# Group-norm statistics across partitions moved from TensorE matmuls to VectorE 32×32 transposes, with the step counts and set-up changed to match

A Trainium2 kernel in raw Bass, reviewed for correctness before it was run.

## The reference

~~~python
import numpy as np
import jax
import jax.numpy as jnp
def _softmax(x, axis=-1):
    return jax.nn.softmax(x, axis=axis)
def _gelu(x):
    return jax.nn.gelu(x, approximate=True)
def _silu(x):
    return jax.nn.silu(x)
def _sigmoid(x):
    return jax.nn.sigmoid(x)
def _layernorm(x, axis=-1, eps=1e-05):
    m = jnp.mean(x, axis=axis, keepdims=True)
    v = jnp.var(x, axis=axis, keepdims=True)
    return (x - m) / jnp.sqrt(v + eps)
def _scatter_add(tgt, idx, src, axis=0):
    return tgt.at[idx].add(src)
def _segment_sum(src, seg, n):
    return jax.ops.segment_sum(src, seg, n)
kernel_name = 'mk_conv_preact_d1_conv_nchw768_r2_e411df'
def setup_inputs(seed: int=0):
    np.random.seed(seed)
    _w = jnp.asarray
    def _rec_inputs():
        import jax
        import jax.numpy as jnp
        _gk = jax.random.key(seed)
        x = -0.0002221 + 1 * jax.random.normal(jax.random.fold_in(_gk, 1), (32, 384, 32, 32), jnp.float32)
        return x
    x = _rec_inputs()
    def _L0_conv_setup():
        import jax, jax.numpy as jnp
        import numpy as np
        DIM = 384
        HEADS = 12
        B, C, H, W = (32, DIM, 32, 32)
        key = jax.random.key(seed)
        k1, k2, k3, k4 = jax.random.split(key, 4)
        x = jax.random.normal(k1, (B, C, H, W), dtype=jnp.float32)
        scale = 1.0 / np.sqrt(DIM)
        qkv_w = jax.random.normal(k2, (DIM, DIM), dtype=jnp.float32) * scale
        temp = jnp.ones((HEADS, 1), dtype=jnp.float32)
        out_w = jax.random.normal(k3, (DIM, DIM), dtype=jnp.float32) * scale
        out_b = jax.random.normal(k4, (DIM,), dtype=jnp.float32) * 0.01
        return {'x': x, 'qkv_w': qkv_w, 'temp': temp, 'out_w': out_w, 'out_b': out_b}
    _L0_conv_all = _L0_conv_setup()
    _L0_conv_in = {k: v for k, v in _L0_conv_all.items() if k in ('qkv_w', 'temp', 'out_w', 'out_b')}
    del _L0_conv_all
    return {'x': x, 'L0_conv_qkv_w': _L0_conv_in['qkv_w'], 'L0_conv_temp': _L0_conv_in['temp'], 'L0_conv_out_w': _L0_conv_in['out_w'], 'L0_conv_out_b': _L0_conv_in['out_b']}
def reference(x, L0_conv_qkv_w, L0_conv_temp, L0_conv_out_w, L0_conv_out_b):
    import jax
    import jax.numpy as jnp
    def _L0_conv_ref(x, qkv_w, temp, out_w, out_b):
        import jax, jax.numpy as jnp
        import numpy as np
        DIM = 384
        HEADS = 12
        B, C, H, W = (32, DIM, 32, 32)
        b, c, hh, ww = x.shape
        n = hh * ww
        d = c // HEADS
        xt = x.reshape(b, c, n).transpose(0, 2, 1)
        w = jnp.einsum('bnc,oc->bno', xt, qkv_w).reshape(b, n, HEADS, d).transpose(0, 2, 1, 3)
        norm = jnp.sqrt(jnp.sum(w * w, axis=-2, keepdims=True))
        w_normed = w / jnp.maximum(norm, 1e-12)
        s = jnp.sum(w_normed * w_normed, axis=-1)
        Pi = jax.nn.softmax(s * temp[None, :, :], axis=1)
        Pi_n = Pi / (jnp.sum(Pi, axis=-1, keepdims=True) + 1e-08)
        dots = jnp.einsum('bhn,bhnd->bhd', Pi_n, w * w)[:, :, None, :]
        attn = 1.0 / (1.0 + dots)
        out = -(w * Pi[..., None]) * attn
        out = out.transpose(0, 2, 1, 3).reshape(b, n, c)
        out = jnp.einsum('bnc,oc->bno', out, out_w) + out_b
        return out.transpose(0, 2, 1).reshape(b, c, hh, ww)
    def _gn(v, G=32, eps=1e-05):
        B_, C_, H_, W_ = v.shape
        g = v.reshape(B_, G, C_ // G, H_, W_)
        m = jnp.mean(g, axis=(2, 3, 4), keepdims=True)
        s = jnp.var(g, axis=(2, 3, 4), keepdims=True)
        return ((g - m) / jnp.sqrt(s + eps)).reshape(v.shape)
    def _ln_c(v, eps=1e-06):
        m = jnp.mean(v, axis=1, keepdims=True)
        s = jnp.var(v, axis=1, keepdims=True)
        return (v - m) / jnp.sqrt(s + eps)
    def _ln_t(v, eps=1e-05):
        m = jnp.mean(v, axis=-1, keepdims=True)
        s = jnp.var(v, axis=-1, keepdims=True)
        return (v - m) / jnp.sqrt(s + eps)
    def _to_tokens(v):
        B_, C_, H_, W_ = v.shape
        return v.reshape(B_, C_, H_ * W_).transpose(0, 2, 1)
    def _from_tokens(t, like):
        B_, C_, H_, W_ = like.shape
        return t.transpose(0, 2, 1).reshape(B_, C_, H_, W_)
    x = x + _L0_conv_ref(_gn(x), L0_conv_qkv_w, L0_conv_temp, L0_conv_out_w, L0_conv_out_b)
    return x
_drawn_inputs = setup_inputs
def setup_inputs(seed=0):
    import zlib
    import numpy as np
    out = dict(_drawn_inputs(seed))
    spreads = {'L0_conv_temp': (1.0, 0.6)}
    factors = {'L0_conv_out_b': 6.263}
    for name, (base, spread) in spreads.items():
        noise = np.random.default_rng([zlib.crc32(name.encode()), seed]).standard_normal(out[name].shape)
        drawn = base * np.exp(spread * noise) if base else spread * noise
        out[name] = jnp.asarray(drawn.astype(out[name].dtype))
    for name, factor in factors.items():
        out[name] = (out[name] * factor).astype(out[name].dtype)
    return out
~~~

## The kernel before

This version passed the check below.

~~~python
from contextlib import ExitStack
import concourse.bass as bass
from concourse import mybir
ALU = mybir.AluOpType
ACT = mybir.ActivationFunctionType
F32 = mybir.dt.float32
F32R = mybir.dt.float32r
I32 = mybir.dt.int32
AX_X = mybir.AxisListType.X
P = 128
GROUPS = 32
GN_EPS = 1e-5
NORM_FLOOR = 1e-12
SUM_FLOOR = 1e-8
SLOTS = 4
BANK = 512
QUAD = 32
RSQRT_SEED = 0x5F3759DF
NEWTON = 3
GN_MEASURED, GN_AGGREGATED, GN_SPREAD, GN_STEPS = 1, 2, 5, 9 + 3 * NEWTON
HEADSUM_STEPS = 4
SM_SHIFTED, SM_PI, SM_PI_SUM, SM_STEPS = 3, 6, 7, 11
U_STEPS = 4
class Image:
    def __init__(self, number, slot):
        self.number, self.slot = number, slot % SLOTS
    def __add__(self, n):
        return Image(self.number + n, self.slot + n)
    def __sub__(self, n):
        return self + -n
    def follows(self, n):
        return not isinstance(self.number, int) or self.number >= n
    def counts(self, each, more=0):
        return self.number * each + more
    def of(self, dram):
        known = isinstance(self.number, int)
        return dram[self.number] if known else dram[bass.ds(self.number, 1)].squeeze(0)
FIRST = Image(0, 0)
def conv_attention(nc, x, qkv_w, temp, out_w, out_b, y):
    B, C, H, W = x.shape
    N = H * W
    HEADS = temp.shape[0]
    D = C // HEADS
    T = C // P
    HPT = P // D
    HALVES = N // BANK
    BLOCKS = N // P
    QUADS = P // QUAD
    PER_GROUP = C // GROUPS // T
    assert D == QUAD and T * P == C and HALVES * BANK == N and PER_GROUP * GROUPS == P
    x_img = x.rearrange("b (p t) h w -> b p (t h w)", t=T)
    y_img = y.rearrange("b (p t) h w -> b p (t h w)", t=T)
    with ExitStack() as ctx:
        def sb(name, shape, dt=F32):
            return ctx.enter_context(nc.sbuf_tensor(name, shape, dt))
        def pb(name, shape):
            return ctx.enter_context(nc.psum_tensor(name, shape, F32))
        def sem(name):
            return ctx.enter_context(nc.semaphore(name))
        X = sb("X", [P, SLOTS, T * N])
        XN = sb("XN", [P, T, N])
        XH = sb("XH", [P, T, N], F32R)
        XL = sb("XL", [P, T, N], F32R)
        WV = sb("WV", [P, 2, T, N])
        WS = sb("WS", [P, 2, T, N])
        UH = sb("UH", [P, T, N], F32R)
        UL = sb("UL", [P, T, N], F32R)
        W1H = sb("W1H", [P, T, C], F32R)
        W1L = sb("W1L", [P, T, C], F32R)
        W2H = sb("W2H", [P, T, C], F32R)
        W2L = sb("W2L", [P, T, C], F32R)
        identity = sb("identity", [P, P])
        group_mean = sb("group_mean", [P, P])
        head_mask = sb("head_mask", [P, T, QUAD])
        ones = sb("ones", [P, P])
        temp_row = sb("temp_row", [1, HEADS])
        temp_o = sb("temp_o", [P, T])
        bias = sb("bias", [P, T])
        stats = sb("stats", [P, T * HALVES, 6])
        part_mv = sb("part_mv", [P, 2])
        wait_cell = sb("wait_cell", [P, 1])
        gmean = sb("gmean", [P, 1])
        dmean = sb("dmean", [P, 1])
        spread = sb("spread", [P, 1])
        gvar = sb("gvar", [P, 1])
        seed = sb("seed", [P, 1])
        root = sb("root", [P, 1])
        root_t = sb("root_t", [P, 2])
        rstd = sb("rstd", [P, 2])
        shift = sb("shift", [P, 2])
        sumsq = sb("sumsq", [P, T])
        inv = sb("inv", [P, 3, T])
        headsum = sb("headsum", [P, T, QUAD])
        ST = sb("ST", [P, BLOCKS, QUAD])
        smax = sb("smax", [P, BLOCKS])
        SE = sb("SE", [P, BLOCKS, HEADS])
        EX = sb("EX", [P, BLOCKS, HEADS])
        ssum = sb("ssum", [P, BLOCKS])
        srec = sb("srec", [P, BLOCKS])
        PI = sb("PI", [P, HEADS, BLOCKS])
        pi_sum = sb("pi_sum", [P, HEADS])
        PIT = sb("PIT", [HEADS * BLOCKS, P])
        PIB = sb("PIB", [P, T, N])
        pick = sb("pick", [P, T, HEADS])
        pi_tot = sb("pi_tot", [P, 3, T])
        dots = sb("dots", [P, 3, T])
        pi_dram = nc.dram_tensor("pi", [HEADS, N], F32).ap()
        acc = pb("acc", [P, T, N])
        scores = pb("scores", [P, BANK])
        turned_pi = scores[0:HEADS * BLOCKS, N // QUADS:N // QUADS + P]
        small = pb("small", [P, BANK])
        gn_ps = small[:, 0:2]
        tot_ps = small[:, 16:16 + HEADS]
        temp_ps = scores[:, 0:HEADS]
        first_loaded = [sem(f"first_loaded_{t}") for t in range(T)]
        x_loaded = sem("x_loaded")
        y_stored = sem("y_stored")
        w1_loaded = sem("w1_loaded")
        w2_loaded = sem("w2_loaded")
        consts_loaded = sem("consts_loaded")
        masks_step = sem("masks_step")
        ones_set = sem("ones_set")
        temp_spread = sem("temp_spread")
        temp_kept = sem("temp_kept")
        weights_turned = sem("weights_turned")
        weights_hi = sem("weights_hi")
        weights_lo = sem("weights_lo")
        gn_step = sem("gn_step")
        gmean_done = sem("gmean_done")
        gvar_done = sem("gvar_done")
        xn_done = sem("xn_done")
        xh_done = sem("xh_done")
        xl_done = sem("xl_done")
        m1_done = sem("m1_done")
        squared = sem("squared")
        w_kept = sem("w_kept")
        headsum_step = sem("headsum_step")
        scores_done = sem("scores_done")
        sm_step = sem("sm_step")
        exp_done = sem("exp_done")
        pi_turned = sem("pi_turned")
        pi_kept = sem("pi_kept")
        pi_written = sem("pi_written")
        tot_done = sem("tot_done")
        pi_spread = [sem(f"pi_spread_{t}") for t in range(T)]
        u_step = sem("u_step")
        uh_done = sem("uh_done")
        ul_done = sem("ul_done")
        m2_done = sem("m2_done")
        y_done = sem("y_done")
        def turned(k):
            return acc[:, k // 2, (k % 2) * BANK:(k % 2) * BANK + C]
        raw_w1 = WV[:, 0].rearrange("p t n -> p (t n)")[:, 0:T * C].rearrange("p (t c) -> p t c", t=T)
        raw_w2 = WS[:, 0].rearrange("p t n -> p (t n)")[:, 0:T * C]
        def has(j):
            return not isinstance(j.number, int) or 0 <= j.number < B
        def norm_of(j):
            n = j.slot % 2
            return rstd[:, n:n + 1], shift[:, n:n + 1]
        def w_tile(j, t):
            return WV[:, j.slot % 2, t, :]
        def square_tile(j, t):
            return WS[:, j.slot % 2, t, :]
        def x_tile(j, t):
            return X[:, j.slot, t * N:(t + 1) * N]
        def pipeline(eng, step, first, last):
            loop_first, loop_end = 2, B - 2
            assert (loop_end - loop_first) % SLOTS == 0
            for i in range(first, loop_first):
                step(Image(i, i))
            with eng.Fori(loop_first, loop_end - SLOTS + 1, SLOTS) as i:
                for k in range(SLOTS):
                    step(Image(i + k, loop_first + k))
            for i in range(loop_end, last + 1):
                step(Image(i, i))
        block = ctx.enter_context(nc.Block())
        @block.sync
        def _(sp):
            def load(j):
                if has(j):
                    if j.follows(2):
                        sp.wait_ge(x_loaded, j.counts(16, -16))
                    sp.dma_start(X[:, j.slot, :], j.of(x_img)).then_inc(x_loaded, 16)
            for t in range(T):
                sp.dma_start(x_tile(FIRST, t), FIRST.of(x_img)[:, t * N:(t + 1) * N]).then_inc(first_loaded[t], 16)
            sp.dma_start(raw_w1, qkv_w.rearrange("(t p) c -> p t c", t=T)).then_inc(w1_loaded, 16)
            sp.dma_start(raw_w2, out_w.rearrange("(p t) o -> p (t o)", t=T)).then_inc(w2_loaded, 16)
            for j in range(1, SLOTS):
                load(Image(j, j))
            def store(j, t):
                if has(j):
                    sp.wait_ge(y_done, j.counts(T, t + 1))
                    sp.dma_start(j.of(y_img)[:, t * N:(t + 1) * N], x_tile(j, t)).then_inc(y_stored, 16)
            def spread_pi(j):
                if has(j):
                    sp.wait_ge(pi_kept, j.counts(1, 1))
                    sp.dma_start(pi_dram.rearrange("h (b n) -> (h b) n", n=P), PIT[:]).then_inc(pi_written, 16)
                    sp.wait_ge(pi_written, j.counts(16, 16))
                    for t in range(T):
                        sp.dma_start(PIB[:, t, :], pi_dram[t * HPT:(t + 1) * HPT].unsqueeze(1).to_broadcast([HPT, D, N]))\
                            .then_inc(pi_spread[t], 16)
            def step(i):
                store(i - 2, 2)
                if has(i - 2) and has(i + 2):
                    sp.wait_ge(y_stored, (i - 2).counts(T * 16, T * 16))
                    load(i + 2)
                spread_pi(i)
                store(i - 1, 0)
                store(i - 1, 1)
            pipeline(sp, step, 0, B + 1)
            sp.wait_ge(y_stored, B * T * 16)
        @block.gpsimd
        def _(pool):
            pool.memset(identity[:], 0.0).then_inc(masks_step, 1)
            pool.memset(group_mean[:], 1.0 / PER_GROUP).then_inc(masks_step, 1)
            pool.memset(head_mask[:], 1.0).then_inc(masks_step, 1)
            pool.wait_ge(masks_step, 3)
            groups = group_mean[:].rearrange("p (g k) -> p g k", k=PER_GROUP)
            pool.affine_select(out=identity[:], in_=identity[:], compare_op=ALU.not_equal, fill=1.0, base=0,
                               pattern=[[-1, P]], channel_multiplier=1).then_inc(masks_step, 1)
            pool.affine_select(out=groups, in_=groups, compare_op=ALU.is_ge, fill=0.0, base=0,
                               pattern=[[-PER_GROUP, GROUPS], [0, PER_GROUP]],
                               channel_multiplier=1).then_inc(masks_step, 1)
            pool.affine_select(out=head_mask[:], in_=head_mask[:], compare_op=ALU.is_ge, fill=0.0, base=0,
                               pattern=[[P, T], [-D, QUAD]], channel_multiplier=1).then_inc(masks_step, 1)
            pool.wait_ge(masks_step, 6)
            pool.affine_select(out=groups, in_=groups, compare_op=ALU.is_ge, fill=0.0, base=PER_GROUP - 1,
                               pattern=[[PER_GROUP, GROUPS], [0, PER_GROUP]],
                               channel_multiplier=-1).then_inc(masks_step, 1)
            pool.affine_select(out=head_mask[:], in_=head_mask[:], compare_op=ALU.is_ge, fill=0.0, base=D - 1,
                               pattern=[[-P, T], [D, QUAD]], channel_multiplier=-1).then_inc(masks_step, 1)
            def u_lo(j, t):
                if has(j):
                    pool.wait_ge(uh_done, j.counts(T, t + 1))
                    if j.follows(1):
                        pool.wait_ge(m2_done, j.counts(T))
                    pool.tensor_tensor(UL[:, t, :], w_tile(j, t), UH[:, t, :].bitcast(F32),
                                       ALU.subtract).then_inc(ul_done, 1)
            def x_lo(j, t):
                if has(j) and j.follows(1):
                    pool.wait_ge(xn_done, j.counts(T, t + 1))
                    pool.wait_ge(xh_done, j.counts(T, t + 1))
                    pool.wait_ge(m1_done, j.counts(T))
                    pool.tensor_tensor(XL[:, t, :], XN[:, t, :], XH[:, t, :].bitcast(F32),
                                       ALU.subtract).then_inc(xl_done, 1)
            def step(i):
                for t in range(T):
                    u_lo(i - 1, t)
                for t in range(T):
                    x_lo(i + 1, t)
            pipeline(pool, step, 0, B)
        @block.scalar
        def _(act):
            act.dma_start(temp_row[:], temp.rearrange("h a -> a h")).then_inc(consts_loaded, 16)
            act.dma_start(bias[:], out_b.rearrange("(p t) -> p t", t=T)).then_inc(consts_loaded, 16)
            for k in range(2 * T):
                act.wait_ge(weights_turned, k + 1)
                act.activation(W1H[:, k, :] if k < T else W2H[:, k - T, :], turned(k), ACT.Copy,
                               scale=1.0 if k < T else -1.0).then_inc(weights_hi, 1)
            def step(i):
                def u_hi(t):
                    j = i - 1
                    if has(j):
                        act.wait_ge(u_step, U_STEPS * j.counts(T, t + 1))
                        if j.follows(1):
                            act.wait_ge(m2_done, j.counts(T))
                        if j.follows(1):
                            act.wait_ge(ul_done, j.counts(T, t + 1 - T))
                        act.activation(UH[:, t, :], w_tile(j, t), ACT.Copy).then_inc(uh_done, 1)
                def square_w(t):
                    if has(i):
                        act.wait_ge(m1_done, i.counts(T, t + 1))
                        if i.follows(2):
                            act.wait_ge(u_step, U_STEPS * i.counts(T, t + 1 - 2 * T))
                            act.wait_ge(scores_done, i.counts(1, -1))
                        if i.follows(1):
                            act.wait_ge(headsum_step, i.counts(HEADSUM_STEPS))
                        act.activation(square_tile(i, t), acc[:, t, :], ACT.Square,
                                       accum_out=sumsq[:, t:t + 1]).then_inc(squared, 1)
                def keep_w(t):
                    if has(i):
                        act.wait_ge(m1_done, i.counts(T, t + 1))
                        if i.follows(2):
                            act.wait_ge(uh_done, i.counts(T, t + 1 - 2 * T))
                            act.wait_ge(ul_done, i.counts(T, t + 1 - 2 * T))
                        act.activation(w_tile(i, t), acc[:, t, :], ACT.Copy).then_inc(w_kept, 1)
                def normalise(t):
                    j = i + 1
                    if has(j) and j.follows(1):
                        rstd_j, shift_j = norm_of(j)
                        act.wait_ge(gn_step, j.counts(GN_STEPS, GN_STEPS))
                        act.wait_ge(xl_done, j.counts(T, t + 1 - T))
                        act.activation(XN[:, t, :], x_tile(j, t), ACT.Identity, bias=shift_j,
                                       scale=rstd_j).then_inc(xn_done, 1)
                def x_hi(t):
                    j = i + 1
                    if has(j):
                        rstd_j, shift_j = norm_of(j)
                        act.wait_ge(gn_step, j.counts(GN_STEPS, GN_STEPS))
                        if j.follows(1):
                            act.wait_ge(m1_done, j.counts(T))
                            act.wait_ge(xl_done, j.counts(T, t + 1 - T))
                        act.activation(XH[:, t, :], x_tile(j, t), ACT.Identity, bias=shift_j,
                                       scale=rstd_j).then_inc(xh_done, 1)
                def exponentials():
                    if has(i):
                        act.wait_ge(sm_step, i.counts(SM_STEPS, SM_SHIFTED))
                        act.activation(EX[:], SE[:], ACT.Exp).then_inc(exp_done, 1)
                def keep_pi():
                    if has(i):
                        act.wait_ge(pi_turned, i.counts(1, 1))
                        if i.follows(1):
                            act.wait_ge(pi_written, i.counts(16))
                        act.activation(PIT[:], turned_pi, ACT.Copy).then_inc(pi_kept, 1)
                square_w(0)
                keep_w(0)
                u_hi(0)
                square_w(1)
                u_hi(1)
                keep_w(1)
                u_hi(2)
                square_w(2)
                keep_w(2)
                normalise(0)
                x_hi(0)
                exponentials()
                normalise(1)
                keep_pi()
                x_hi(1)
                normalise(2)
                x_hi(2)
            pipeline(act, step, -1, B)
        @block.tensor
        def _(pe):
            def turn_weights(ks):
                columns1 = raw_w1.rearrange("p o (c k) -> p k o c", k=T)
                columns2 = raw_w2.rearrange("p (m o c) -> p o m c", m=T, o=T)
                for k in ks:
                    for m in range(T):
                        raw = columns1[:, k, m, :] if k < T else columns2[:, k - T, m, :]
                        last = pe.transpose(turned(k)[:, m * P:(m + 1) * P], raw, identity[:])
                    last.then_inc(weights_turned, 1)
            def term(out, m, left, right, n, k):
                w, r = left[n == 1], right[n == 2]
                for h in range(HALVES):
                    last = pe.matmul(out[:, h * BANK:(h + 1) * BANK], w[:, k, m * P:(m + 1) * P],
                                     r[:, k, h * BANK:(h + 1) * BANK], start=(n == 0 and k == 0),
                                     stop=(n == 2 and k == T - 1))
                return last
            def product(out, m, left, right, before, inside):
                order = [(n, k) for k in range(T) for n in (0, 1)] + [(2, k) for k in range(T)]
                for n, k in order:
                    before(n, k)
                    if (n, k) in inside:
                        inside[n, k]()
                    last = term(out, m, left, right, n, k)
                return last
            def first_product(i, t, inside):
                def before(n, k):
                    if t == 0 and n == 0:
                        pe.wait_ge(xh_done, i.counts(T, k + 1))
                    if t == 0 and n == 2:
                        pe.wait_ge(xl_done, i.counts(T, k + 1))
                if has(i):
                    if i.follows(2):
                        pe.wait_ge(y_done, i.counts(T, t + 1 - 2 * T))
                    elif i.follows(1):
                        pe.wait_ge(squared, i.counts(T, t + 1 - T))
                        pe.wait_ge(w_kept, i.counts(T, t + 1 - T))
                    product(acc[:, t, :], t, (W1H, W1L), (XH, XL), before, inside).then_inc(m1_done, 1)
            def second_product(j, t, inside):
                def before(n, k):
                    if t == 0 and n == 0:
                        pe.wait_ge(uh_done, j.counts(T, k + 1))
                    if t == 0 and n == 2:
                        pe.wait_ge(ul_done, j.counts(T, k + 1))
                if not has(j):
                    for other in inside.values():
                        other()
                    return
                pe.wait_ge(squared, (j + 1).counts(T, t + 1))
                pe.wait_ge(w_kept, (j + 1).counts(T, t + 1))
                product(acc[:, t, :], t, (W2H, W2L), (UH, UL), before, inside).then_inc(m2_done, 1)
            def last_product(j):
                for k in range(T):
                    last_k = k == T - 1
                    for n, t in [(n, t) for n in (0, 1) for t in range(T)] + [(2, t) for t in range(T)]:
                        if n == 0 and t == 0:
                            pe.wait_ge(uh_done, j.counts(T, k + 1))
                        if n == 2 and t == 0:
                            pe.wait_ge(ul_done, j.counts(T, k + 1))
                        if n == 0 and k == 0:
                            pe.wait_ge(y_done, j.counts(T, t + 1 - T))
                        last = term(acc[:, t, :], t, (W2H, W2L), (UH, UL), n, k)
                        if n == 2 and last_k:
                            last.then_inc(m2_done, 1)
            def group_means(j):
                if has(j):
                    if has(j - 2):
                        pe.wait_ge(sm_step, (j - 2).counts(SM_STEPS, SM_PI_SUM + 1))
                    pe.wait_ge(gn_step, j.counts(GN_STEPS, GN_AGGREGATED))
                    pe.matmul(gn_ps[:, 0:1], group_mean[:], part_mv[:, 0:1], start=True, stop=True).then_inc(gmean_done, 1)
            def group_variances(j):
                if has(j):
                    pe.wait_ge(gn_step, j.counts(GN_STEPS, GN_SPREAD))
                    pe.matmul(gn_ps[:, 1:2], group_mean[:], spread[:], start=True, stop=True).then_inc(gvar_done, 1)
            def head_sums(i):
                if not has(i):
                    return
                pe.wait_ge(headsum_step, i.counts(HEADSUM_STEPS, HEADSUM_STEPS))
                pe.wait_ge(squared, i.counts(T, T))
                if i.follows(1):
                    pe.wait_ge(sm_step, i.counts(SM_STEPS, 1 - SM_STEPS))
                if i.follows(1):
                    pe.wait_ge(pi_kept, i.counts(1))
                for t in range(T):
                    for q in range(QUADS):
                        block_q = square_tile(i, t).rearrange("p (b q r) -> p q b r", q=QUADS, r=QUAD)[:, q]
                        last = pe.matmul(scores[q * QUAD:(q + 1) * QUAD, 0:N // QUADS], headsum[:, t, :],
                                         block_q, start=(t == 0), stop=(t == T - 1))
                last.then_inc(scores_done, 1)
            def pi_sums(i):
                if has(i):
                    pe.wait_ge(sm_step, i.counts(SM_STEPS, SM_PI_SUM))
                    pe.matmul(tot_ps, ones[:], pi_sum[:], start=True, stop=True).then_inc(tot_done, 1)
            def turn_pi(i):
                if has(i):
                    pe.wait_ge(sm_step, i.counts(SM_STEPS, SM_PI))
                    pe.transpose(turned_pi, PI[:].rearrange("p h b -> p (h b)"), identity[:]).then_inc(pi_turned, 1)
            def step(i):
                if not has(i) and has(i - 1):
                    last_product(i - 1)
                    return
                def means(j):
                    return lambda: group_means(j)
                def variances(j):
                    return lambda: group_variances(j)
                early = {0: ({}, {(0, 0): means(i + 1)}, {(0, 0): variances(i + 1)}),
                         1: ({(2, 0): means(i + 1), (2, 1): variances(i + 1)}, {}, {})}.get(i.number if not i.follows(2) else None, ({}, {}, {}))
                for t in range(T):
                    first_product(i, t, early[t])
                second_product(i - 1, 0, {(2, 0): lambda: head_sums(i)})
                second_product(i - 1, 1, {(1, 1): lambda: turn_pi(i), (2, 0): lambda: pi_sums(i)})
                second_product(i - 1, 2, {(1, 1): means(i + 2), (2, 2): variances(i + 2)} if i.follows(1) else {})
            pe.wait_ge(masks_step, 8)
            group_means(FIRST)
            pe.wait_ge(w1_loaded, 16)
            turn_weights(range(T))
            group_variances(FIRST)
            pe.wait_ge(w2_loaded, 16)
            turn_weights(range(T, 2 * T))
            pe.wait_ge(consts_loaded, 32)
            pe.wait_ge(ones_set, 1)
            pe.matmul(temp_ps, ones[0:1, :], temp_row[0:1, :], start=True, stop=True).then_inc(temp_spread, 1)
            pe.wait_ge(weights_lo, 2 * T)
            pipeline(pe, step, 0, B)
        @block.vector
        def _(dve):
            def at_channels(out, per_head):
                return dve.tensor_tensor(out, head_mask[:, :, 0:HEADS],
                                         per_head.unsqueeze(1).to_broadcast([P, T, HEADS]), ALU.mult)
            dve.memset(ones[:], 1.0).then_inc(ones_set, 1)
            def weights_lower():
                for k in range(2 * T):
                    dve.wait_ge(weights_hi, k + 1)
                    hi, lo = (W1H[:, k, :], W1L[:, k, :]) if k < T else (W2H[:, k - T, :], W2L[:, k - T, :])
                    dve.scalar_tensor_tensor(lo, turned(k), 1.0 if k < T else -1.0, hi.bitcast(F32), ALU.mult,
                                             ALU.subtract).then_inc(weights_lo, 1)
                dve.wait_ge(temp_spread, 1)
                at_channels(pick[:], temp_ps).then_inc(temp_kept, 1)
                dve.wait_ge(temp_kept, 1)
                dve.tensor_reduce(temp_o[:], pick[:], AX_X, ALU.add).then_inc(temp_kept, 1)
            def chain(semaphore, base):
                done = [0]
                def link(instruction, follows=True):
                    done[0] += 1
                    instruction.then_inc(semaphore, 1)
                    if follows:
                        dve.wait_ge(semaphore, base + done[0])
                return link
            def group_stats(j, tiles):
                if not has(j):
                    return
                if j.follows(1):
                    dve.wait_ge(x_loaded, j.counts(16))
                for t in tiles:
                    if not j.follows(1):
                        dve.wait_ge(first_loaded[t], 16)
                    for h in range(HALVES):
                        last = dve.bn_stats(stats[:, t * HALVES + h, :], x_tile(j, t)[:, h * BANK:(h + 1) * BANK])
                    if t == T - 1:
                        last.then_inc(gn_step, 1)
            def group_moments(j):
                if not has(j):
                    return
                dve.wait_ge(gn_step, j.counts(GN_STEPS, GN_MEASURED))
                dve.memset(wait_cell[:], 0.0)
                dve.bn_aggr(part_mv[:], stats[:].rearrange("p k s -> p (k s)")).then_inc(gn_step, 1)
            def group_spread(j):
                if not has(j):
                    return
                link = chain(gn_step, j.counts(GN_STEPS, GN_AGGREGATED))
                dve.wait_ge(gmean_done, j.counts(1, 1))
                link(dve.tensor_copy(gmean[:], gn_ps[:, 0:1]))
                link(dve.tensor_tensor(dmean[:], part_mv[:, 0:1], gmean[:], ALU.subtract))
                link(dve.scalar_tensor_tensor(spread[:], dmean[:], dmean[:, 0:1], part_mv[:, 1:2], ALU.mult, ALU.add),
                     follows=False)
            def group_norm(j):
                if not has(j):
                    return
                link = chain(gn_step, j.counts(GN_STEPS, GN_SPREAD))
                rstd_j, shift_j = norm_of(j)
                dve.wait_ge(gvar_done, j.counts(1, 1))
                link(dve.tensor_scalar(gvar[:], gn_ps[:, 1:2], GN_EPS, None, ALU.add))
                link(dve.tensor_scalar(seed[:].bitcast(I32), gvar[:].bitcast(I32), 1, None, ALU.logical_shift_right))
                link(dve.tensor_scalar(root[:].bitcast(I32), seed[:].bitcast(I32), -1.0, float(RSQRT_SEED),
                                       ALU.mult, ALU.add))
                for n in range(NEWTON):
                    link(dve.scalar_tensor_tensor(root_t[:, 0:1], root[:], root[:, 0:1], gvar[:], ALU.mult, ALU.mult))
                    link(dve.tensor_scalar(root_t[:, 1:2], root_t[:, 0:1], -0.5, 1.5, ALU.mult, ALU.add))
                    if n == NEWTON - 1 and j.follows(2):
                        dve.wait_ge(xn_done, j.counts(T, -T))
                        dve.wait_ge(xh_done, j.counts(T, -T))
                    link(dve.tensor_tensor(rstd_j if n == NEWTON - 1 else root[:], root[:], root_t[:, 1:2], ALU.mult))
                link(dve.scalar_tensor_tensor(shift_j, gmean[:], -1.0, rstd_j, ALU.mult, ALU.mult), follows=False)
            def normalise_first():
                rstd_j, shift_j = norm_of(FIRST)
                dve.wait_ge(gn_step, GN_STEPS)
                for t in range(T):
                    dve.tensor_scalar(XN[:, t, :], x_tile(FIRST, t), rstd_j, shift_j, ALU.mult, ALU.add)\
                        .then_inc(xn_done, 1)
                    dve.wait_ge(xn_done, t + 1)
                    dve.wait_ge(xh_done, t + 1)
                    dve.tensor_tensor(XL[:, t, :], XN[:, t, :], XH[:, t, :].bitcast(F32), ALU.subtract)\
                        .then_inc(xl_done, 1)
            def head_sum_weights(j):
                if not has(j):
                    return
                link = chain(headsum_step, j.counts(HEADSUM_STEPS))
                dve.wait_ge(squared, j.counts(T, T))
                link(dve.tensor_scalar(inv[:, 0, :], sumsq[:], NORM_FLOOR ** 2, None, ALU.max))
                link(dve.reciprocal(inv[:, 1, :], inv[:, 0, :]))
                if not j.follows(1):
                    dve.wait_ge(temp_kept, 2)
                link(dve.tensor_tensor(inv[:, 2, :], inv[:, 1, :], temp_o[:], ALU.mult))
                if j.follows(1):
                    dve.wait_ge(scores_done, j.counts(1))
                link(dve.tensor_tensor(headsum[:], head_mask[:],
                                       inv[:, 2, :].unsqueeze(2).to_broadcast([P, T, QUAD]), ALU.mult), follows=False)
            def softmax_shift(j):
                if not has(j):
                    return
                link = chain(sm_step, j.counts(SM_STEPS))
                dve.wait_ge(scores_done, j.counts(1, 1))
                link(dve.transpose(ST[:].rearrange("p b h -> p (b h)"), scores[:, 0:N // QUADS]))
                link(dve.tensor_reduce(smax[:], ST[:, :, 0:HEADS], AX_X, ALU.max))
                link(dve.tensor_tensor(SE[:], ST[:, :, 0:HEADS],
                                       smax[:].unsqueeze(2).to_broadcast([P, BLOCKS, HEADS]), ALU.subtract),
                     follows=False)
            def softmax_divide(j):
                if not has(j):
                    return
                link = chain(sm_step, j.counts(SM_STEPS, SM_SHIFTED))
                dve.wait_ge(exp_done, j.counts(1, 1))
                link(dve.tensor_reduce(ssum[:], EX[:], AX_X, ALU.add))
                link(dve.reciprocal(srec[:], ssum[:]))
                if j.follows(1):
                    dve.wait_ge(pi_turned, j.counts(1))
                link(dve.tensor_tensor(PI[:].rearrange("p h b -> p b h"), EX[:], srec[:].unsqueeze(2).to_broadcast([P, BLOCKS, HEADS]), ALU.mult))
                if j.follows(1):
                    dve.wait_ge(tot_done, j.counts(1))
                link(dve.tensor_reduce(pi_sum[:], PI[:], AX_X, ALU.add), follows=False)
            def pi_totals(j):
                if not has(j):
                    return
                link = chain(sm_step, j.counts(SM_STEPS, SM_PI_SUM))
                dve.wait_ge(tot_done, j.counts(1, 1))
                link(at_channels(pick[:], tot_ps))
                link(dve.tensor_reduce(pi_tot[:, 0, :], pick[:], AX_X, ALU.add))
                link(dve.tensor_scalar(pi_tot[:, 1, :], pi_tot[:, 0, :], SUM_FLOOR, None, ALU.add))
                link(dve.reciprocal(pi_tot[:, 2, :], pi_tot[:, 1, :]))
            def weigh(j, t):
                if not has(j):
                    return
                link = chain(u_step, U_STEPS * j.counts(T, t))
                dve.wait_ge(pi_spread[t], j.counts(16, 16))
                dve.wait_ge(squared, j.counts(T, t + 1))
                dve.wait_ge(w_kept, j.counts(T, t + 1))
                dve.wait_ge(scores_done, j.counts(1, 1))
                link(dve.tensor_tensor_reduce(square_tile(j, t), PIB[:, t, :], square_tile(j, t), 1.0, 0.0, ALU.mult, ALU.add,
                                              dots[:, 0, t:t + 1]))
                link(dve.tensor_scalar(dots[:, 1, t:t + 1], dots[:, 0, t:t + 1], pi_tot[:, 2, t:t + 1], 1.0,
                                       ALU.mult, ALU.add))
                link(dve.reciprocal(dots[:, 2, t:t + 1], dots[:, 1, t:t + 1]))
                link(dve.scalar_tensor_tensor(w_tile(j, t), w_tile(j, t), dots[:, 2, t:t + 1], PIB[:, t, :], ALU.mult,
                                              ALU.mult), follows=False)
            def finish(j, t):
                if not has(j):
                    return
                dve.wait_ge(m2_done, j.counts(T, t + 1))
                dve.scalar_tensor_tensor(x_tile(j, t), acc[:, t, :], bias[:, t:t + 1], x_tile(j, t),
                                         ALU.add, ALU.add).then_inc(y_done, 1)
            def step(i):
                weigh(i - 1, 0)
                finish(i - 2, 2)
                weigh(i - 1, 1)
                weigh(i - 1, 2)
                if i.follows(0):
                    group_norm(i + 1)
                head_sum_weights(i)
                group_stats(i + 2, [0])
                softmax_shift(i)
                softmax_divide(i)
                group_stats(i + 2, range(1, T))
                group_moments(i + 2)
                finish(i - 1, 0)
                pi_totals(i)
                finish(i - 1, 1)
                group_spread(i + 2)
            group_stats(FIRST, range(T))
            group_moments(FIRST)
            group_spread(FIRST)
            group_norm(FIRST)
            weights_lower()
            normalise_first()
            pipeline(dve, step, -1, B + 1)
_INS = ["x", "L0_conv_qkv_w", "L0_conv_temp", "L0_conv_out_w", "L0_conv_out_b"]
def kernel(**inputs):
    import numpy as _np
    import concourse.bacc as _bacc
    from concourse import mybir as _mybir
    from concourse.bass_utils import run_bass_kernel_spmd as _run
    nc = _bacc.Bacc("TRN2", target_bir_lowering=False, num_devices=1)
    arrays, args = {}, []
    for name in _INS:
        a = _np.ascontiguousarray(inputs[name])
        arrays[f"in_{name}"] = a
        args.append(nc.dram_tensor(f"in_{name}", a.shape, _mybir.dt.from_np(a.dtype), kind="ExternalInput").ap())
    shape = arrays["in_x"].shape
    args.append(nc.dram_tensor("out_y", shape, _mybir.dt.float32, kind="ExternalOutput").ap())
    conv_attention(nc, *args)
    r = _run(nc, [arrays], core_ids=[0])
    return r.results[0]["out_y"]
~~~

## The change

The group-norm mean and variance must be combined over the four partitions that share a group. The old version did this with two small matmuls against `group_mean`, which tied VectorE and TensorE together twice per image. The new version places each partition's mean and variance in column 0 of a zeroed `part_mv`, transposes 32×32 blocks so that a quadrant's 32 values lie along one row, and does the group sums and the Newton reciprocal root there. A second transpose returns scale and shift to one value per partition, so TensorE is left to the main products.

~~~diff
--- before.py
+++ after.py
@@ -16,9 +16,9 @@
 BANK = 512
 QUAD = 32
 RSQRT_SEED = 0x5F3759DF
 NEWTON = 3
-GN_MEASURED, GN_AGGREGATED, GN_SPREAD, GN_STEPS = 1, 2, 5, 9 + 3 * NEWTON
+GN_MEASURED, GN_AGGREGATED, GN_VARIANCES, GN_STEPS = 1, 2, 8, 13 + 3 * NEWTON
 HEADSUM_STEPS = 4
 SM_SHIFTED, SM_PI, SM_PI_SUM, SM_STEPS = 3, 6, 7, 11
 U_STEPS = 4
 class Image:
@@ -69,26 +69,28 @@
         W1L = sb("W1L", [P, T, C], F32R)
         W2H = sb("W2H", [P, T, C], F32R)
         W2L = sb("W2L", [P, T, C], F32R)
         identity = sb("identity", [P, P])
-        group_mean = sb("group_mean", [P, P])
         head_mask = sb("head_mask", [P, T, QUAD])
         ones = sb("ones", [P, P])
         temp_row = sb("temp_row", [1, HEADS])
         temp_o = sb("temp_o", [P, T])
         bias = sb("bias", [P, T])
         stats = sb("stats", [P, T * HALVES, 6])
-        part_mv = sb("part_mv", [P, 2])
         wait_cell = sb("wait_cell", [P, 1])
-        gmean = sb("gmean", [P, 1])
-        dmean = sb("dmean", [P, 1])
-        spread = sb("spread", [P, 1])
-        gvar = sb("gvar", [P, 1])
-        seed = sb("seed", [P, 1])
-        root = sb("root", [P, 1])
-        root_t = sb("root_t", [P, 2])
-        rstd = sb("rstd", [P, 2])
-        shift = sb("shift", [P, 2])
+        part_mv = sb("part_mv", [P, 2, QUAD])
+        turned_mv = sb("turned_mv", [P, 2, QUAD])
+        gsum = sb("gsum", [P, QUAD // PER_GROUP])
+        dmean = sb("dmean", [P, QUAD])
+        dmean2 = sb("dmean2", [P, QUAD])
+        spread = sb("spread", [P, QUAD])
+        gvarsum = sb("gvarsum", [P, QUAD // PER_GROUP])
+        gvar = sb("gvar", [P, QUAD // PER_GROUP])
+        seed = sb("seed", [P, QUAD // PER_GROUP])
+        root = sb("root", [P, QUAD // PER_GROUP])
+        root_t = sb("root_t", [P, 2, QUAD // PER_GROUP])
+        turned_norm = sb("turned_norm", [P, 2, QUAD])
+        norm = sb("norm", [P, 2, 2, QUAD])
         sumsq = sb("sumsq", [P, T])
         inv = sb("inv", [P, 3, T])
         headsum = sb("headsum", [P, T, QUAD])
         ST = sb("ST", [P, BLOCKS, QUAD])
@@ -108,10 +110,9 @@
         acc = pb("acc", [P, T, N])
         scores = pb("scores", [P, BANK])
         turned_pi = scores[0:HEADS * BLOCKS, N // QUADS:N // QUADS + P]
         small = pb("small", [P, BANK])
-        gn_ps = small[:, 0:2]
-        tot_ps = small[:, 16:16 + HEADS]
+        tot_ps = small[:, 0:HEADS]
         temp_ps = scores[:, 0:HEADS]
         first_loaded = [sem(f"first_loaded_{t}") for t in range(T)]
         x_loaded = sem("x_loaded")
         y_stored = sem("y_stored")
@@ -125,10 +126,8 @@
         weights_turned = sem("weights_turned")
         weights_hi = sem("weights_hi")
         weights_lo = sem("weights_lo")
         gn_step = sem("gn_step")
-        gmean_done = sem("gmean_done")
-        gvar_done = sem("gvar_done")
         xn_done = sem("xn_done")
         xh_done = sem("xh_done")
         xl_done = sem("xl_done")
         m1_done = sem("m1_done")
@@ -154,10 +153,9 @@
         raw_w2 = WS[:, 0].rearrange("p t n -> p (t n)")[:, 0:T * C]
         def has(j):
             return not isinstance(j.number, int) or 0 <= j.number < B
         def norm_of(j):
-            n = j.slot % 2
-            return rstd[:, n:n + 1], shift[:, n:n + 1]
+            return norm[:, j.slot % 2, 0, 0:1], norm[:, j.slot % 2, 1, 0:1]
         def w_tile(j, t):
             return WV[:, j.slot % 2, t, :]
         def square_tile(j, t):
             return WS[:, j.slot % 2, t, :]
@@ -211,23 +209,15 @@
             sp.wait_ge(y_stored, B * T * 16)
         @block.gpsimd
         def _(pool):
             pool.memset(identity[:], 0.0).then_inc(masks_step, 1)
-            pool.memset(group_mean[:], 1.0 / PER_GROUP).then_inc(masks_step, 1)
             pool.memset(head_mask[:], 1.0).then_inc(masks_step, 1)
-            pool.wait_ge(masks_step, 3)
-            groups = group_mean[:].rearrange("p (g k) -> p g k", k=PER_GROUP)
+            pool.wait_ge(masks_step, 2)
             pool.affine_select(out=identity[:], in_=identity[:], compare_op=ALU.not_equal, fill=1.0, base=0,
                                pattern=[[-1, P]], channel_multiplier=1).then_inc(masks_step, 1)
-            pool.affine_select(out=groups, in_=groups, compare_op=ALU.is_ge, fill=0.0, base=0,
-                               pattern=[[-PER_GROUP, GROUPS], [0, PER_GROUP]],
-                               channel_multiplier=1).then_inc(masks_step, 1)
             pool.affine_select(out=head_mask[:], in_=head_mask[:], compare_op=ALU.is_ge, fill=0.0, base=0,
                                pattern=[[P, T], [-D, QUAD]], channel_multiplier=1).then_inc(masks_step, 1)
-            pool.wait_ge(masks_step, 6)
-            pool.affine_select(out=groups, in_=groups, compare_op=ALU.is_ge, fill=0.0, base=PER_GROUP - 1,
-                               pattern=[[PER_GROUP, GROUPS], [0, PER_GROUP]],
-                               channel_multiplier=-1).then_inc(masks_step, 1)
+            pool.wait_ge(masks_step, 4)
             pool.affine_select(out=head_mask[:], in_=head_mask[:], compare_op=ALU.is_ge, fill=0.0, base=D - 1,
                                pattern=[[-P, T], [D, QUAD]], channel_multiplier=-1).then_inc(masks_step, 1)
             def u_lo(j, t):
                 if has(j):
@@ -354,9 +344,9 @@
                     if (n, k) in inside:
                         inside[n, k]()
                     last = term(out, m, left, right, n, k)
                 return last
-            def first_product(i, t, inside):
+            def first_product(i, t):
                 def before(n, k):
                     if t == 0 and n == 0:
                         pe.wait_ge(xh_done, i.counts(T, k + 1))
                     if t == 0 and n == 2:
@@ -366,9 +356,9 @@
                         pe.wait_ge(y_done, i.counts(T, t + 1 - 2 * T))
                     elif i.follows(1):
                         pe.wait_ge(squared, i.counts(T, t + 1 - T))
                         pe.wait_ge(w_kept, i.counts(T, t + 1 - T))
-                    product(acc[:, t, :], t, (W1H, W1L), (XH, XL), before, inside).then_inc(m1_done, 1)
+                    product(acc[:, t, :], t, (W1H, W1L), (XH, XL), before, {}).then_inc(m1_done, 1)
             def second_product(j, t, inside):
                 def before(n, k):
                     if t == 0 and n == 0:
                         pe.wait_ge(uh_done, j.counts(T, k + 1))
@@ -393,18 +383,8 @@
                             pe.wait_ge(y_done, j.counts(T, t + 1 - T))
                         last = term(acc[:, t, :], t, (W2H, W2L), (UH, UL), n, k)
                         if n == 2 and last_k:
                             last.then_inc(m2_done, 1)
-            def group_means(j):
-                if has(j):
-                    if has(j - 2):
-                        pe.wait_ge(sm_step, (j - 2).counts(SM_STEPS, SM_PI_SUM + 1))
-                    pe.wait_ge(gn_step, j.counts(GN_STEPS, GN_AGGREGATED))
-                    pe.matmul(gn_ps[:, 0:1], group_mean[:], part_mv[:, 0:1], start=True, stop=True).then_inc(gmean_done, 1)
-            def group_variances(j):
-                if has(j):
-                    pe.wait_ge(gn_step, j.counts(GN_STEPS, GN_SPREAD))
-                    pe.matmul(gn_ps[:, 1:2], group_mean[:], spread[:], start=True, stop=True).then_inc(gvar_done, 1)
             def head_sums(i):
                 if not has(i):
                     return
                 pe.wait_ge(headsum_step, i.counts(HEADSUM_STEPS, HEADSUM_STEPS))
@@ -430,24 +410,16 @@
             def step(i):
                 if not has(i) and has(i - 1):
                     last_product(i - 1)
                     return
-                def means(j):
-                    return lambda: group_means(j)
-                def variances(j):
-                    return lambda: group_variances(j)
-                early = {0: ({}, {(0, 0): means(i + 1)}, {(0, 0): variances(i + 1)}),
-                         1: ({(2, 0): means(i + 1), (2, 1): variances(i + 1)}, {}, {})}.get(i.number if not i.follows(2) else None, ({}, {}, {}))
                 for t in range(T):
-                    first_product(i, t, early[t])
+                    first_product(i, t)
                 second_product(i - 1, 0, {(2, 0): lambda: head_sums(i)})
                 second_product(i - 1, 1, {(1, 1): lambda: turn_pi(i), (2, 0): lambda: pi_sums(i)})
-                second_product(i - 1, 2, {(1, 1): means(i + 2), (2, 2): variances(i + 2)} if i.follows(1) else {})
-            pe.wait_ge(masks_step, 8)
-            group_means(FIRST)
+                second_product(i - 1, 2, {})
+            pe.wait_ge(masks_step, 5)
             pe.wait_ge(w1_loaded, 16)
             turn_weights(range(T))
-            group_variances(FIRST)
             pe.wait_ge(w2_loaded, 16)
             turn_weights(range(T, 2 * T))
             pe.wait_ge(consts_loaded, 32)
             pe.wait_ge(ones_set, 1)
@@ -459,8 +431,9 @@
             def at_channels(out, per_head):
                 return dve.tensor_tensor(out, head_mask[:, :, 0:HEADS],
                                          per_head.unsqueeze(1).to_broadcast([P, T, HEADS]), ALU.mult)
             dve.memset(ones[:], 1.0).then_inc(ones_set, 1)
+            dve.memset(part_mv[:], 0.0).then_inc(ones_set, 1)
             def weights_lower():
                 for k in range(2 * T):
                     dve.wait_ge(weights_hi, k + 1)
                     hi, lo = (W1H[:, k, :], W1L[:, k, :]) if k < T else (W2H[:, k - T, :], W2L[:, k - T, :])
@@ -494,36 +467,48 @@
                 if not has(j):
                     return
                 dve.wait_ge(gn_step, j.counts(GN_STEPS, GN_MEASURED))
                 dve.memset(wait_cell[:], 0.0)
-                dve.bn_aggr(part_mv[:], stats[:].rearrange("p k s -> p (k s)")).then_inc(gn_step, 1)
-            def group_spread(j):
+                dve.bn_aggr(part_mv[:, :, 0], stats[:].rearrange("p k s -> p (k s)")).then_inc(gn_step, 1)
+            def over_groups(row):
+                return row.rearrange("p (g k) -> p g k", k=PER_GROUP)
+            def to_partitions(row):
+                return row.unsqueeze(2).to_broadcast([P, QUAD // PER_GROUP, PER_GROUP])
+            def group_variances(j):
                 if not has(j):
                     return
                 link = chain(gn_step, j.counts(GN_STEPS, GN_AGGREGATED))
-                dve.wait_ge(gmean_done, j.counts(1, 1))
-                link(dve.tensor_copy(gmean[:], gn_ps[:, 0:1]))
-                link(dve.tensor_tensor(dmean[:], part_mv[:, 0:1], gmean[:], ALU.subtract))
-                link(dve.scalar_tensor_tensor(spread[:], dmean[:], dmean[:, 0:1], part_mv[:, 1:2], ALU.mult, ALU.add),
-                     follows=False)
+                dve.wait_ge(gn_step, j.counts(GN_STEPS, GN_AGGREGATED))
+                link(dve.transpose(turned_mv[:].rearrange("p k q -> p (k q)"), part_mv[:].rearrange("p k q -> p (k q)")))
+                link(dve.tensor_reduce(gsum[:], over_groups(turned_mv[:, 0, :]), AX_X, ALU.add))
+                link(dve.scalar_tensor_tensor(over_groups(dmean[:]), to_partitions(gsum[:]), 1.0 / PER_GROUP,
+                                              over_groups(turned_mv[:, 0, :]), ALU.mult, ALU.subtract))
+                link(dve.tensor_tensor(dmean2[:], dmean[:], dmean[:], ALU.mult))
+                link(dve.tensor_tensor(spread[:], dmean2[:], turned_mv[:, 1, :], ALU.add))
+                link(dve.tensor_reduce(gvarsum[:], over_groups(spread[:]), AX_X, ALU.add), follows=False)
             def group_norm(j):
                 if not has(j):
                     return
-                link = chain(gn_step, j.counts(GN_STEPS, GN_SPREAD))
-                rstd_j, shift_j = norm_of(j)
-                dve.wait_ge(gvar_done, j.counts(1, 1))
-                link(dve.tensor_scalar(gvar[:], gn_ps[:, 1:2], GN_EPS, None, ALU.add))
+                link = chain(gn_step, j.counts(GN_STEPS, GN_VARIANCES))
+                dve.wait_ge(gn_step, j.counts(GN_STEPS, GN_VARIANCES))
+                link(dve.tensor_scalar(gvar[:], gvarsum[:], 1.0 / PER_GROUP, GN_EPS, ALU.mult, ALU.add))
                 link(dve.tensor_scalar(seed[:].bitcast(I32), gvar[:].bitcast(I32), 1, None, ALU.logical_shift_right))
                 link(dve.tensor_scalar(root[:].bitcast(I32), seed[:].bitcast(I32), -1.0, float(RSQRT_SEED),
                                        ALU.mult, ALU.add))
                 for n in range(NEWTON):
-                    link(dve.scalar_tensor_tensor(root_t[:, 0:1], root[:], root[:, 0:1], gvar[:], ALU.mult, ALU.mult))
-                    link(dve.tensor_scalar(root_t[:, 1:2], root_t[:, 0:1], -0.5, 1.5, ALU.mult, ALU.add))
-                    if n == NEWTON - 1 and j.follows(2):
-                        dve.wait_ge(xn_done, j.counts(T, -T))
-                        dve.wait_ge(xh_done, j.counts(T, -T))
-                    link(dve.tensor_tensor(rstd_j if n == NEWTON - 1 else root[:], root[:], root_t[:, 1:2], ALU.mult))
-                link(dve.scalar_tensor_tensor(shift_j, gmean[:], -1.0, rstd_j, ALU.mult, ALU.mult), follows=False)
+                    link(dve.scalar_tensor_tensor(root_t[:, 0, :], root[:], -0.5, root[:], ALU.mult, ALU.mult))
+                    link(dve.tensor_tensor(root_t[:, 1, :], root_t[:, 0, :], gvar[:], ALU.mult))
+                    if n < NEWTON - 1:
+                        link(dve.scalar_tensor_tensor(root[:], root_t[:, 1, :], 1.5, root[:], ALU.add, ALU.mult))
+                link(dve.scalar_tensor_tensor(over_groups(turned_norm[:, 0, :]), to_partitions(root_t[:, 1, :]), 1.5,
+                                              to_partitions(root[:]), ALU.add, ALU.mult))
+                link(dve.scalar_tensor_tensor(over_groups(turned_norm[:, 1, :]), to_partitions(gsum[:]),
+                                              -1.0 / PER_GROUP, over_groups(turned_norm[:, 0, :]), ALU.mult, ALU.mult))
+                if j.follows(2):
+                    dve.wait_ge(xn_done, j.counts(T, -T))
+                    dve.wait_ge(xh_done, j.counts(T, -T))
+                link(dve.transpose(norm[:, j.slot % 2].rearrange("p k q -> p (k q)"),
+                                   turned_norm[:].rearrange("p k q -> p (k q)")), follows=False)
             def normalise_first():
                 rstd_j, shift_j = norm_of(FIRST)
                 dve.wait_ge(gn_step, GN_STEPS)
                 for t in range(T):
@@ -615,12 +600,13 @@
                 group_moments(i + 2)
                 finish(i - 1, 0)
                 pi_totals(i)
                 finish(i - 1, 1)
-                group_spread(i + 2)
+                group_variances(i + 2)
             group_stats(FIRST, range(T))
+            dve.wait_ge(ones_set, 2)
             group_moments(FIRST)
-            group_spread(FIRST)
+            group_variances(FIRST)
             group_norm(FIRST)
             weights_lower()
             normalise_first()
             pipeline(dve, step, -1, B + 1)
~~~

## The check

The check is the build for the chip, then a run in the instruction-level simulator with its race detector on. The run must end, and the outputs must be finite and agree with the reference within bounds. The ways it can end:

A. it passes
B. a data race: two accesses to the same memory (SBUF, PSUM or DRAM) that nothing orders, a PSUM bank conflict among them
C. a semaphore race: a wait that different increments can meet, or an increment or clear that is not ordered with a wait and can change what the wait sees
D. deadlock or hang: instructions wait on each other for ever, whether the build finds the cycle, the simulator stops, or the run times out
E. NaN or inf turns up in an output or on the way
F. wrong values: finite, but they differ from the reference by more than the check allows
G. a read of memory that was never written or still holds another tile's data, or an access out of bounds
H. the build refuses the kernel: no space, an operand or instruction that the hardware rules do not allow, or a check of the builder such as low-precision accumulation
I. the chip stops the program with an error

## The review, before the run

**Step counts on `gn_step`.** `group_stats` gives 1 and `bn_aggr` gives 2. `group_variances` has six links, reaching 8, which is `GN_VARIANCES`. `group_norm` adds three (11), then 3 + 3 + 2 over the Newton trips (19), because the last trip skips the root update. Two `turned_norm` writes and the final transpose give 22. `GN_STEPS` is 13 + 9 = 22, so ScalarE's `j.counts(GN_STEPS, GN_STEPS)` and `normalise_first` wait for exactly the last transpose.

**Same-engine ordering.** Every link waits for its own count, except the two marked `follows=False`. The first of these is `gvarsum`, covered by the new wait on `GN_VARIANCES` at the head of `group_norm`. The second is the final transpose, covered by the next image's waits, which need all 22. `bn_aggr` into the first transpose is covered by the explicit `GN_AGGREGATED` wait. `gsum` lives from `group_variances(j)` to `group_norm(j)`. `group_norm(i + 1)` runs before `group_variances(i + 2)` in each step, so it is not overwritten early.

**`norm` slots.** Image j reuses the slot of j−2. Before the transpose, `xn_done` and `xh_done` must reach (j−1)·T, so images 0..j−2 have been normalised. Images 0 and 1 have no earlier reader. The two slots are disjoint columns.

**Transpose layout.** `turned_mv[32q, k, j]` is `part_mv[32q+j, k, 0]`, the same block form that `ST` already relies on. Four adjacent columns are one group, since a partition holds three channels and a group has twelve. The return transpose puts row 32q, column i into `norm[32q+i, k, 0]`, which `norm_of` reads.

**Unwritten bytes.** `part_mv` is zeroed whole, and `dve.wait_ge(ones_set, 2)` orders that before `bn_aggr`. The other 31 rows of each quadrant give gvar = 1e-5 and a finite root near 316. All 32 columns of `turned_norm` are written.

**`ones_set`.** TensorE still waits for 1 while VectorE now increments twice. The `ones` memset comes first on the same in-order engine. The passing version already has the same pattern in `weights_turned` and `xh_done`.

**`masks_step`.** Two memsets, two selects and one last select make 5. The waits at 2, 4 and 5 match.

**Orderings that came free with the removed waits.** First products still wait on `y_done`, or on `squared` and `w_kept`. Head sums wait on `headsum_step`, `squared`, `sm_step` and `pi_kept`. The next `pi_sums` needs the next image's step 7, which implies that the previous `tot_ps` read is over. VectorE's writes to `headsum`, `PI` and `pi_sum` have their own waits on `scores_done`, `pi_turned` and `tot_done`. The `small` bank now holds only `tot_ps`, so it has fewer conflicts than before.

**Deadlock.** The change removes cross-engine waits and adds only waits of VectorE on its own earlier work.

**Numerics.** `root_t[1]` is −0.5·r²·g and the update is (that + 1.5)·r, for three Newton trips in all. Variance is mean(var) plus mean of squared deviations over equal counts, then `GN_EPS`. Shift is −gsum/4·rstd. This equals the old formula.

**Space.** SBUF use is about 197,500 bytes per partition, against roughly 213,000 usable. PSUM stays at 8 banks.

**Least trust.** Some operand forms are new here. `bn_aggr` writes `part_mv[:, :, 0]`, two elements 32 apart. `scalar_tensor_tensor` takes `to_partitions(...)`, two free dimensions with a zero step, where earlier uses had one. Shapes agree ([P, 8, 4] throughout), two free dimensions is modest, and broadcast operands already pass in `tensor_tensor`. A builder refusal is the main remaining risk.

Chances: A 88%, B 3%, C 1%, D 1%, E 0.5%, F 2%, G 0.5%, H 3.5%, I 0.5%.

Forecast: A

## The result

The version passed the check.

## An earlier try

An earlier version of this change failed with a data race:

~~~text
RaceCondition: Single-core race (core 0)
READ(norm) without proper synchronization with prior op WRITE(norm) which is DVE instruction #30, but this READ is only synchronized with DVE instructions through #29.
Prior Instruction I-2648 : DVE StreamTranspose wait:S[gn_step]>=21 out=[dt.float32@norm_set:[[128, 128], [1, 64]]] in=[dt.float32@turned_norm_set:[[64, 128], [1, 64]]]  update:S[gn_step]++1
Current Instruction I-578 : ACT Activation wait:S[gn_step]>=21 out=[dt.float32r@XH_set:[[3072, 128], [1, 1024]]] in=[dt.float32@X_set:[[12288, 128], [1, 1024]], dt.float32@norm_set+32:[[128, 128], [1, 1]], dt.float32@norm_set:[[128, 128], [1, 1]], 0] func=ActivationFunctionType.Identity  update:S[xh_done]++1
~~~

From that version to this one:

~~~diff
--- before.py
+++ after.py
@@ -17,7 +17,7 @@
 QUAD = 32
 RSQRT_SEED = 0x5F3759DF
 NEWTON = 3
-GN_MEASURED, GN_AGGREGATED, GN_VARIANCES, GN_STEPS = 1, 2, 8, 12 + 3 * NEWTON
+GN_MEASURED, GN_AGGREGATED, GN_VARIANCES, GN_STEPS = 1, 2, 8, 13 + 3 * NEWTON
 HEADSUM_STEPS = 4
 SM_SHIFTED, SM_PI, SM_PI_SUM, SM_STEPS = 3, 6, 7, 11
 U_STEPS = 4
~~~

## Why

**The count that publishes `norm`.** ScalarE reads scale and shift from `norm` after `act.wait_ge(gn_step, j.counts(GN_STEPS, GN_STEPS))`. That wait is sound only if `GN_STEPS` equals the number of increments one image makes, with the last one on the transpose that writes `norm`.

For image 0 the increments are:
- the last `bn_stats` gives 1 and `bn_aggr` gives 2;
- the six links of `group_variances` reach 8, which is `GN_VARIANCES`;
- three links in `group_norm` reach 11;
- the Newton trips add 3, 3 and 2, because of `if n < NEWTON - 1`, and reach 19;
- the two writes of `turned_norm` reach 21;
- the transpose into `norm` makes 22.

The line `GN_STEPS = 1, 2, 8, 13 + 3 * NEWTON` gives 22.

**The earlier try decides this point.** Its only printed difference is `12 + 3 * NEWTON`, which is 21. In the report the transpose itself waits for `S[gn_step]>=21`, and so does the activation that writes `XH` and reads `norm_set`. Only image 0 has a ScalarE wait of 21, since image 1 would wait for 42. Both instructions are therefore released by the 21st increment, and nothing orders the read after the write. With 22, the read needs the increment that the transpose carries.

Further effects of 21 follow from the code but are not run. The base for image 1 would be 21 while 22 increments had been made, so each link's wait would be met one instruction early, and the drift would grow with each image. A constant of 23 would hang: VectorE alone raises `gn_step`, and in `normalise_first` it would wait for 23 after making 22.

**Dependent VectorE steps.** The Trainium skill's page "VectorE: DVE Perf Modes" says that the pipeline flush between two VectorE instructions does not make a same-engine read-after-write safe. Here `chain` supplies the waits. In `group_variances` and `group_norm` two instructions have `follows=False`. The one that writes `gvarsum` is covered by the wait for `GN_VARIANCES` at the head of `group_norm`. The final transpose is covered by every reader's wait for `GN_STEPS`, and by the next image's waits, whose base includes all 22.

**Reuse of buffers.** Two images apart share a half of `norm`. Before the transpose, `dve.wait_ge(xn_done, j.counts(T, -T))` and the `xh_done` wait require images 0 to j−2 to have been normalised. `gsum` is written in `group_variances` and last read in `group_norm`. `step` places `group_norm(i + 1)` before `group_variances(i + 2)`, so the value lives long enough.

**Layout and unused lanes.** A transpose by 32×32 blocks keeps each quadrant to itself, and 32 partitions hold eight whole groups of four. Column 0 of `part_mv` becomes row 32q of `turned_mv`. The return transpose brings row 32q of `turned_norm` to column 0 of `norm`, which `norm_of` reads. The other rows end in columns 1 to 31, which nothing reads. `dve.memset(part_mv[:], 0.0)` still matters: without it the transpose would read unwritten bytes. That failure is not run.

**What remains open.** The evidence is one pass and one failing constant. Removing the memset, the `ones_set` wait or the `xn_done` and `xh_done` waits is not run, so their necessity is argued from code only. The size of the numerical error and any change in speed are not shown.

## On a chip

The Newton seed is computed with integer views far above 2^24, while the skill page "VectorE: DVE Perf Modes" gives that engine fp32 internal arithmetic, so the rounding of the seed on a chip is open, though the three Newton steps should absorb a small difference. The code had that seed before the change. Nothing shown tests the new zero-step operands or the strided `bn_aggr` output on silicon.

## The review in hindsight

The forecast was right. The deciding step was the sum under "Step counts on `gn_step`": "because the last trip skips the root update", then 22 for the final transpose, set against ScalarE's wait for `GN_STEPS`. The earlier try failed on exactly that number, with 21 in place of 22, so the review checked the one place shown to have broken.

It named operand forms as the place of least trust. The earlier try reached the race detector with the same instructions, so those forms had already been built there. The review had no such run to go on, and its guess does not affect its conclusion.

Its treatment of the unwritten bytes was correct, with a finite root in the idle rows. It could have added that those rows reach only columns of `norm` that `norm_of` never reads.

## What to carry to other kernels

When a chain of instructions shares one counting semaphore and a constant stands for its length, recount every increment after an edit, including loop trips that skip a step, and check that the last one belongs to the instruction whose output others read. A constant one too small lets the consumer start beside the final write, as the earlier try showed. VectorE's in-order issue does not replace the wait between a write and a dependent read on the same engine.
